# A change to a kernel

A Trainium2 kernel in raw Bass. Each change is traced through the code before it is run; then its result is given, and at the end why.

## The inputs

The reference program's inputs, by name, type and shape:

~~~text
x: float32 [50000, 128]
src: int32 [25000]
dst: int32 [25000]
edge_attr_4: float32 [25000, 4]
edge_attr_8: float32 [25000, 8]
edge_type_8: int32 [25000]
node_vec1: float32 [50000, 1]
node_vec1_n2: float32 [50000, 1]
L0_gnn_W: float32 [128, 128]
L1_gnn_W: float32 [2, 8, 128, 128]
L1_gnn_att_q: float32 [2, 128, 1]
L1_gnn_att_k: float32 [2, 128, 1]
L1_gnn_bias: float32 [2, 128]
L2_gnn_w1_s: float32 [32, 32]
L2_gnn_w1_v: float32 [32, 32]
L2_gnn_Wfc1: float32 [8, 64]
L2_gnn_Wfc2: float32 [64, 128]
L2_gnn_w2_s: float32 [2, 32, 32]
L2_gnn_w2_v: float32 [2, 32, 32]
L3_gnn_ln_g: float32 [128]
L3_gnn_ln_b: float32 [128]
L3_gnn_W1: float32 [128, 128]
L3_gnn_a1s: float32 [4, 32]
L3_gnn_a1d: float32 [4, 32]
L3_gnn_b1: float32 [128]
L3_gnn_W2: float32 [128, 128]
L3_gnn_a2s: float32 [8, 16]
L3_gnn_a2d: float32 [8, 16]
L3_gnn_b2: float32 [128]
L3_gnn_Wu: float32 [256, 128]
L3_gnn_bu: float32 [128]
~~~

## The kernel

This version passes the check below. Parts that the changes do not touch are left out, as marked.

~~~python
from collections import namedtuple
from contextlib import ExitStack
import numpy as np
import concourse.bass as bass
from concourse import mybir
F32 = mybir.dt.float32
F16 = mybir.dt.float16
I32 = mybir.dt.int32
ALU = mybir.AluOpType
ACT = mybir.ActivationFunctionType
AX = mybir.AxisListType
N, D = 50000, 128
# ... lines 13 to 15 left out
HW = J * P
EP = -(-E // 1024) * 1024
T = EP // P
W = EP // P
EROWS = E // W
HL = 512
NPAD = -(-N // HL) * HL
HR = NPAD // HL
NV = 400
NVR = N // NV
R_ = 8
# ... lines 27 to 34 left out
TABROWS = N + EP
HROWS = EP + 1
class Chain:
    def __init__(self, eng, sem, per=0, g=None):
        self.eng, self.sem, self.per, self.n, self.i, self.g = eng, sem, per, 0, None, g
# ... lines 40 to 46 left out
    def step(self, instruction):
        instruction.then_inc(self.sem, 1)
        self.n += 1
        value = self.n if self.i is None else self.i * self.per + self.n + self.base
        self.eng.wait_ge(self.sem, value)
        if self.g:
            self.eng.sem_inc(self.g.state.waits, 1)
def wait_alone(g, eng, sem, value):
    eng.wait_ge(sem, value)
    eng.sem_inc(g.state.waits, 1)
def events(g, prefix, names):
    return namedtuple("Events", names)(*[g.sem(prefix + n) for n in names])
class State:
    def __init__(self):
        self.sems, self.runs, self.waits, self.msg = [], 0, None, None
def edges_copy(nc, g):
    ctx = ExitStack()
    s_pad, s_in, s_copy, s_v, s_flag, s_pe = (g.sem("ec_" + n) for n in ("pad", "in", "copy", "v", "flag", "pe"))
    with ctx:
# ... lines 66 to 93 left out
        def _(v):
            v.memset(one[:, 0, :], float(127 * HL))
            v.memset(one[:, 1, :], float(N))
# ... lines 97 to 99 left out
            v.memset(ends[0:1, 1:2], float(N + 1)).then_inc(s_pad, 1)
            c = Chain(v, s_v)
# ... lines 102 to 113 left out
def edges_sorted(nc, g):
# ... lines 115 to 118 left out
    s_row, s_taken, s_tri, s_col, s_v, s_place, s_read, s_put = (
        g.sem("ep_" + n) for n in ("row", "taken", "tri", "col", "v", "place", "read", "put"))
    with ctx:
# ... lines 122 to 139 left out
        def _(sp):
            with if_unsorted(g, sp):
# ... lines 142 to 146 left out
                def body(i, base, n):
                    wait_alone(g, sp, s_read, i + 1)
                    for k, a in enumerate((g.src, g.dst, g.typ)):
                        sp.dma_start(lists[0:n, k:k + 1], a[bass.ds(base, n)].unsqueeze(1)).then_inc(s_col, 16)
                    sp.dma_start(a4[0:n, :], g.attr4[bass.ds(base, n), :]).then_inc(s_col, 16)
                    sp.dma_start(a8[0:n, :], g.attr8[bass.ds(base, n), :]).then_inc(s_col, 16)
                tiles(sp, body)
        @block.gpsimd
        def _(pool):
            with if_unsorted(g, pool):
# ... lines 157 to 162 left out
                def body(i, base, n):
                    wait_alone(g, pool, s_place, i + 1)
                    wait_alone(g, pool, s_col, i * 80 + 80)
                    for dest, rows in outs:
                        k = 1 if dest is g.dst_s else 0
                        pool.indirect_dma_start(dest, bass.IndirectOffsetOnAxis(ap=place[0:n, k:k + 1], axis=0), rows[0:n, :], None).then_inc(s_put, 16)
# ... lines 169 to 172 left out
        def _(v):
            with if_unsorted(g, v):
# ... lines 175 to 179 left out
                c = Chain(v, s_v, 4 + 2 * CUT)
                def body(i, base, n):
                    c.turn(i)
                    block_ = row[0:n, bass.ds(base, n)]
# ... lines 184 to 194 left out
def dense_identity(nc, g):
    ctx = ExitStack()
    s_i = g.sem("s_ident")
# ... lines 198 to 225 left out
def edges_in(nc, g):
    ctx = ExitStack()
    s_load, s_vec, s_back, s_v, s_wide, s_pe = (g.sem("ei_" + n) for n in ("load", "vec", "back", "v", "wide", "pe"))
# ... lines 229 to 232 left out
    with ctx:
# ... lines 234 to 259 left out
        def _(v):
            c = Chain(v, s_v)
# ... lines 262 to 270 left out
            v.tensor_scalar(vec[:, SRC_C, :], vec[:, SRC_H, :], float(N - 1), None, ALU.min)
            v.tensor_scalar(vec[:, DST_C, :], nearf[:, 1, :], float(N - 1), None, ALU.min)
            c.step(v.tensor_scalar(real[:, :], nearf[:, 1, :], float(N), None, ALU.is_lt))
# ... lines 274 to 288 left out
def degrees(nc, g):
    ctx = ExitStack()
    PER = 8
    s_all, s_cmp, s_mm, s_out, s_v, s_z, s_deg = (g.sem("dg_" + n) for n in ("all", "cmp", "mm", "out", "v", "z", "deg"))
    with ctx:
# ... lines 294 to 297 left out
        lo1 = sb("dg_lo1", [P, PER, HL], F16)
        hi1 = sb("dg_hi1", [P, PER, P], F16)
# ... lines 300 to 309 left out
        def _(v):
            v.memset(zh[:, :], 0.0).then_inc(s_z, 1)
            c = Chain(v, s_v)
# ... lines 313 to 316 left out
            v.sem_inc(s_cmp, PER)
            with v.Fori(0, T // PER) as i:
                for k in range(PER):
                    v.wait_ge(s_mm, i * PER + k + 1)
                    v.tensor_scalar(hi1[:, k, :], g.iota_lo[:, 0:P], part[:, 0, bass.ds(i * PER + k, 1)], None, ALU.is_equal)
                    v.tensor_scalar(lo1[:, k, :], g.iota_lo[:, :], part[:, 1, bass.ds(i * PER + k, 1)], None,
# ... lines 323 to 326 left out
        def _(pe):
            pe.wait_ge(s_z, 1)
            pe.matmul(ps[:, :], zh[:, 0:P], zh[:, :], start=True, stop=False)
            pe.sem_inc(s_mm, PER)
            with pe.Fori(0, T // PER) as i:
                for k in range(PER):
                    pe.wait_ge(s_cmp, i * PER + PER + k + 1)
                    pe.matmul(ps[:, :], hi1[:, k, :], lo1[:, k, :], start=False, stop=False).then_inc(s_mm, 1)
            pe.matmul(ps[:, :], zh[:, 0:P], zh[:, :], start=False, stop=True).then_inc(s_all, 1)
def node_info(nc, g):
    ctx = ExitStack()
    s_in, s_a, s_z, s_row, s_out = (g.sem("ni_" + n) for n in ("in", "a", "z", "row", "out"))
    with ctx:
# ... lines 340 to 344 left out
        def _(sp):
            for k, a in ((0, g.deg_s[0:N]), (2, g.vec1[:, 0]), (3, g.vec2[:, 0])):
# ... lines 347 to 351 left out
        def _(a):
            a.preload_act_table_set("natural_log_exp_and_others")
            a.wait_ge(s_in, 48)
            a.activation(cols[:, 0, :], cols[:, 0, :], ACT.Ln).then_inc(s_a, 1)
            a.wait_ge(s_a, 1)
            a.activation(cols[:, 0, :], cols[:, 0, :], ACT.Exp, scale=-0.5).then_inc(s_a, 1)
        @block.vector
        def _(v):
            v.memset(cols[:, 1, :], 0.0).then_inc(s_z, 1)
            v.wait_ge(s_z, 1)
            v.wait_ge(s_a, 2)
            v.wait_ge(s_in, 48)
            v.tensor_copy(rows[:, :, :].rearrange("p w k -> p k w"), cols[:, :, :]).then_inc(s_row, 1)
def edge_columns(nc, g):
    ctx = ExitStack()
    s_v = g.sem("cl_v")
    with ctx:
# ... lines 369 to 371 left out
        def _(v):
            c = Chain(v, s_v)
# ... lines 374 to 380 left out
            for dest, base, other in ((g.row_x, N, 0), (g.row_h, 0, EP)):
# ... lines 382 to 389 left out
def weights(nc, g):
    ctx = ExitStack()
    s_ld, s_z, s_zd, s_big, s_bl, s_pe, s_v, s_a, s_d, s_w = (g.sem("wt_" + n) for n in ("ld", "z", "zd", "big", "bl", "pe", "v", "a", "d", "w"))
    with ctx:
# ... lines 394 to 419 left out
        S, V = MUL, 3 * MUL
        pieces = [(g.w1big_s[0:S, 0:S], g.L2_w1_s), (g.w2big_s[0:S, 0:S], g.L2_w2_s[0, :, :]),
                  (g.w2big_s[S:2 * S, 0:S], g.L2_w2_s[1, :, :])]
        for i in range(3):
            at = lambda rows, base: rows[base:base + V, S:S + V].rearrange("(u a) (w b) -> a b u w", a=3, b=3)[i, i, :, :]
            pieces += [(at(g.w1big_s, S), g.L2_w1_v), (at(g.w2big_s, 2 * S), g.L2_w2_v[0, :, :]),
                       (at(g.w2big_s, 2 * S + V), g.L2_w2_v[1, :, :])]
# ... lines 427 to 446 left out
        def _(v):
# ... lines 448 to 450 left out
            c = Chain(v, s_v)
# ... lines 452 to 466 left out
        def _(pe):
# ... lines 468 to 473 left out
            pe.wait_ge(s_v, 2)
            for n in range(16):
                last = pe.matmul(pm[:, 0, n:n + 1], wT[:, n, :], g.att_q[:, n // R_:n // R_ + 1], start=True, stop=True)
            last.then_inc(s_pe, 1)
            for k in range(2):
                last = pe.matmul(pm[:, 0, 16:16 + 2 * NH], wT[:, 16 + k, :], att[:, k, :], start=(k == 0), stop=(k == 1))
            last.then_inc(s_pe, 1)
            for k in range(2):
                pe.matmul(pm[:, 1, 0:P], ones[:, :], g.wu[:, k, :], start=(k == 0), stop=(k == 1))
            pe.matmul(pm[0:1, 1, P:2 * P], g.b1_col[:, 0:1], g.ident[:, :], start=True, stop=True).then_inc(s_pe, 1)
def stats(v, c, g, x4, st, mv, done):
    for j in range(J):
        last = v.bn_stats(st[:, j, :], x4[:, j, :])
    c.step(last)
    v.sem_inc(g.state.waits, 1)
    for j in range(J):
        last = v.bn_aggr(mv[:, j, :], st[:, j, :])
    last.then_inc(done, 1)
def rstd(a, g, c, mv, rs, done):
    c.step(a.activation(rs[:, :], mv[:, :, 1], ACT.Ln, bias=g.eps_ln[:, :]))
    a.activation(rs[:, :], rs[:, :], ACT.Exp, scale=-0.5).then_inc(done, 1)
def normalise(v, x4, mv, rs, y4, done):
    for j in range(J):
        last = v.tensor_scalar(y4[:, j, :], x4[:, j, :], mv[:, j, 0:1], rs[:, j:j + 1], ALU.subtract, ALU.mult)
    last.then_inc(done, 1)
def transpose4(pe, g, ps, y4, done):
    for j in range(J):
        last = pe.transpose(ps[:, j * P:(j + 1) * P], y4[:, j, :], g.ident[:, :])
    last.then_inc(done, 1)
def four(t):
    return t.rearrange("p (j f) -> p j f", j=J)
def node_dense(nc, g):
    by = Cut(4)
    H, SUP = by.H, by.size
    ctx = ExitStack()
    names = "st rs ya t1 e1 yy ss ssw ri q r2 x1 z sz rz nm hh sh rh nn t2 e2 o eo u ou zz zh fo".split()
    ev = events(g, "nd_", names)
    s_v, s_a, s_p, s_q, l_i, w_i = (g.sem("nd_" + n) for n in ("v", "a", "p", "pq", "li", "wi"))
    l_x, l_d, w_1, w_o = ([g.sem(f"nd_{n}{h}") for h in range(H)] for n in ("lx", "ld", "w1", "wo"))
    with ctx:
        sb = lambda n, s, d=F32: ctx.enter_context(nc.sbuf_tensor("nd_" + n, s, d))
        each_part = lambda n, s: [sb(f"{n}{h}", s) for h in range(H)]
        x, y, junk, x1, z, hh, n_, ot, et = (each_part(n, [P, J, P]) for n in ("x", "y", "junk", "x1", "z", "hh", "n", "ot", "et"))
        aT, nT = each_part("aT", [P, HW]), each_part("nT", [P, HW])
        eo, ro, u = (each_part(n, [P, 2, HW]) for n in ("eo", "ro", "u"))
        st, mv, stz, mvz, sth, mvh = (each_part(n, [P, J, 6 if n[:2] == "st" else 2]) for n in ("st", "mv", "stz", "mvz", "sth", "mvh"))
        rs, rz, rh, nm, ss, ssw, ri, q, deg, inv = (each_part(n, [P, J]) for n in ("rs", "rz", "rh", "nm", "ss", "ssw", "ri", "q", "deg", "inv"))
        pO = [ctx.enter_context(nc.psum_tensor(f"nd_pO{h}", [P, 2, HW], F32)) for h in range(H)]
        block = ctx.enter_context(nc.Block())
        FULL = N // SUP
        TURNS = FULL + 1
        PUTS = 5
        PER_PUT, PER = T // PUTS, T // (TURNS - PUTS)
        assert PER_PUT * PUTS == T and PER * (TURNS - PUTS) == T
        put_now, no_now = sb("put_now", [P, PER_PUT], I32), sb("no_now", [P, PER_PUT])
        slot = sb("slot", [P, 2, PER, 4])
        at_src, at_dst = sb("at_src", [P, PER], I32), sb("at_dst", [P, PER], I32)
        EARLY, LATE = (0, 1), (2, 3)
        def sweep(chain, eng, turn):
            nobody = (0, ())
            turn((0, EARLY), nobody, nobody)
            turn((0, LATE), (0, EARLY), nobody)
            with eng.Fori(0, FULL) as i:
                if chain:
                    chain.turn(i)
                turn((i + 1, EARLY), (i, LATE), (i, EARLY))
                turn((i + 1, LATE), (i + 1, EARLY), (i, LATE))
            if chain:
                chain.turn(FULL)
            turn(nobody, (FULL, LATE), (FULL, EARLY))
            turn(nobody, nobody, (FULL, LATE))
        def rows(a, base, h):
            return a[bass.ds(base, SUP), :].rearrange("(p j) f -> p j f", j=H * J)[:, h * J:(h + 1) * J, :]
        @block.sync
        def _(sp):
            def load(base, part, i=None):
                for h in part:
# ... lines 551 to 553 left out
                    sp.dma_start(deg[h][:, :], g.deg_s[bass.ds(base, SUP)].rearrange("(p j) -> p j", j=H * J)[:, h * J:(h + 1) * J]).then_inc(l_d[h], 16)
# ... lines 555 to 561 left out
                        sp.dma_start(rows(table, base, h), x1[h][:, :, :]).then_inc(w_1[h], 16)
            def store_result(i, base, part):
                if i is FULL and part is EARLY:
                    for k in range(H):
                        wait_alone(g, sp, w_o[k], 16 * FULL)
                for h in part:
                    wait_alone(g, sp, ev.fo, by.now(i, h))
                    sp.dma_start(rows(g.out, base, h), ot[h][:, :, :]).then_inc(w_o[h], 16)
            def body(i, base, base1, base2):
                if base1 is not None:
                    load(base1, LATE, i)
                store_x1(i, base, LATE)
                store_result(i, base, EARLY)
                if base2 is not None:
                    load(base2, EARLY, i + 1)
                if base1 is not None:
                    store_x1(FULL if base2 is None else i + 1, base1, EARLY)
                store_result(i, base, LATE)
            load(0, EARLY)
            load(0, LATE)
            load(SUP, EARLY, 0)
            store_x1(0, 0, EARLY)
            with sp.Fori(0, FULL - 2) as i:
                body(i, i * SUP, i * SUP + SUP, i * SUP + 2 * SUP)
            last = N - SUP
            body(FULL - 2, (FULL - 2) * SUP, (FULL - 1) * SUP, last)
            body(FULL - 1, (FULL - 1) * SUP, last, None)
            body(FULL, last, None, None)
            for h in range(H):
                sp.wait_ge(w_1[h], 32 * (FULL + 1))
                sp.wait_ge(w_o[h], 16 * (FULL + 1))
        @block.gpsimd
        def _(pool):
            by.credit(pool, ev.zh)
            info = g.info_s.rearrange("(n k) o -> n (k o)", k=4)
            def hidden(i):
                for h in range(H):
                    pool.wait_ge(ev.hh, by.now(i, h))
                    pool.tensor_tensor(z[h][:, :, :], z[h][:, :, :], hh[h][:, :, :], ALU.add).then_inc(ev.zz, 1)
                    pool.wait_ge(ev.zz, by.before(i, h))
                    pool.tensor_tensor(z[h][:, :, :], z[h][:, :, :], g.bu_rows[:, :].unsqueeze(1).broadcast_to([P, J, P]), ALU.add).then_inc(ev.zh, 1)
            c = Chain(pool, s_p, 2, g)
            with pool.Fori(0, PUTS) as i:
                c.turn(i)
# ... lines 606 to 611 stand in the diff
                wait_alone(g, pool, w_i, i * 16 * PER_PUT + 16 * PER_PUT)
            c = Chain(pool, s_q, 4, g)
            with pool.Fori(0, TURNS - PUTS) as i:
                c.turn(i)
                c.step(pool.tensor_copy(at_src[:, :], g.src_c[:, bass.ds(i * PER, PER)]))
# ... lines 617 to 622 stand in the diff
                wait_alone(g, pool, l_i, i * 32 * PER + 32 * PER)
                c.step(pool.tensor_copy(g.by_src[:, bass.ds(i * PER, PER), :], slot[:, 0, :, :]))
                c.step(pool.tensor_copy(g.by_dst[:, bass.ds(i * PER, PER), :], slot[:, 1, :, :]))
        @block.vector
        def _(v):
            by.credit(v, ev.st, ev.ya, ev.ssw, ev.q, ev.x1, ev.z, ev.sz, ev.nm, ev.sh, ev.nn, ev.u, ev.fo)
            c = Chain(v, s_v, 7 * H)
            def x_stats(i, part):
                for h in part:
                    v.wait_ge(l_x[h], 16 * i + 16)
                    stats(v, c, g, x[h], st[h], mv[h], ev.st)
            def x_normed(i, part):
                for h in part:
                    v.wait_ge(ev.rs, by.now(i, h))
                    v.wait_ge(ev.t1, by.before(i, h))
                    normalise(v, x[h], mv[h], rs[h], y[h], ev.ya)
            def squares_scaled(i, part):
                for h in part:
                    v.wait_ge(l_d[h], 16 * i + 16)
                    c.step(v.reciprocal(inv[h][:, :], deg[h][:, :]))
                    v.wait_ge(ev.ss, by.now(i, h))
                    c.step(v.tensor_tensor(ssw[h][:, :], ss[h][:, :], inv[h][:, :], ALU.mult))
                    c.step(v.tensor_tensor(ssw[h][:, :], ssw[h][:, :], inv[h][:, :], ALU.mult))
                    v.tensor_scalar(ssw[h][:, :], ssw[h][:, :], 1e-30, None, ALU.max).then_inc(ev.ssw, 1)
            def tanh_scale(i, part):
                for h in part:
                    v.wait_ge(ev.ri, by.now(i, h))
                    c.step(v.scalar_tensor_tensor(q[h][:, :], ri[h][:, :], 1e12, inv[h][:, :], ALU.min, ALU.mult))
                    v.tensor_scalar(q[h][:, :], q[h][:, :], 2.0, None, ALU.mult).then_inc(ev.q, 1)
            def x_after(i, part):
                for h in part:
                    v.wait_ge(ev.r2, by.now(i, h))
                    v.wait_ge(w_1[h], 32 * i)
                    v.scalar_tensor_tensor(x1[h][:, :, :], x[h][:, :, :], 1.0, et[h][:, :, :], ALU.add, ALU.subtract).then_inc(ev.x1, 1)
                    v.wait_ge(ev.x1, by.now(i, h))
# ... lines 658 to 698 left out
        def _(a):
            a.preload_act_table_set("natural_log_exp_and_others")
            c = Chain(a, s_a, 6 * H)
# ... lines 702 to 815 left out
class Cut:
# ... lines 817 to 844 left out
    def span(self, i, h):
        return bass.ds(i * self.size + h * HW, HW)
    def tiles(self, i, h):
        return bass.ds(i * self.H * J + h * J, J)
    def edge_rows(self, a, base, i, h):
        return a[bass.ds(i * self.size + base + h * HW, HW), :].rearrange("(j p) f -> p j f", p=P)
# ... lines 851 to 857 left out
def gather(pool, table, index, dest, done):
    for j in range(J):
        pool.indirect_dma_start(dest[:, j, :], None, table, bass.IndirectOffsetOnAxis(ap=index[:, j:j + 1], axis=0)).then_inc(done, 16)
def layer0_edges(nc, g):
    by = Cut(4)
    H = by.H
    ctx = ExitStack()
    names = "st sd rs rd ys yd ts td gs gd sc yy ss ssw ri q r2 x1 sx rx yx tx hx pq pe".split()
    ev = events(g, "e0_", names)
    s_v, s_a, s_p, s_0 = g.sem("e0_v"), g.sem("e0_a"), g.sem("e0_p"), g.sem("e0_zero")
    l_s, l_d, l_k, w_x, w_q = ([g.sem(f"e0_{n}{h}") for h in range(H)] for n in ("ls", "ld", "lk", "wx", "wq"))
    with ctx:
        sb, each_part, bank = by.allocators(nc, ctx, "e0_")
        xs, xd, y, yx, junk, et, x1 = (each_part(n, [P, J, P]) for n in ("xs", "xd", "y", "yx", "junk", "et", "x1"))
        yd = each_part("yd", [P, J, P])
        keep, gT, dT, hT = (each_part(n, [P, HW]) for n in ("keep", "gT", "dT", "hT"))
        agg = each_part("agg", [P, HW])
        at_s, at_d = each_part("at_s", [P, J], I32), each_part("at_d", [P, J], I32)
        st, mv, sd, md, sx, mx = (each_part(n, [P, J, 6 if n[0] == "s" else 2]) for n in ("st", "mv", "sd", "md", "sx", "mx"))
        rs, rd, rx, ns, nd, ss, ssw, ri, q = (each_part(n, [P, J]) for n in ("rs", "rd", "rx", "ns", "nd", "ss", "ssw", "ri", "q"))
        pq = each_part("pq", [R_, HW])
        pS = pY = pQ = bank("pS")
        pD = pX = bank("pD")
        block = ctx.enter_context(nc.Block())
        @block.sync
        def _(sp):
            def load(i, part):
                for h in part:
                    wait_alone(g, sp, ev.sc, by.before(i, h))
                    sp.dma_start(keep[h][:, :], by.row_part(g.keep_s, i, h)).then_inc(l_k[h], 16)
            def store(i, part):
                for h in part:
                    wait_alone(g, sp, ev.x1, by.now(i, h))
                    sp.dma_start(by.edge_rows(g.tab_a, N, i, h), x1[h][:, :, :]).then_inc(w_x[h], 16)
                for h in part:
                    wait_alone(g, sp, ev.pe, by.now(i, h))
                    sp.dma_start(g.pq_s[:, by.span(i, h)], pq[h][:, :]).then_inc(w_q[h], 16)
            by.sweep_ahead(sp, load, store)
            for h in range(H):
                sp.wait_ge(w_x[h], 16 * by.turns(h))
                sp.wait_ge(w_q[h], 16 * by.turns(h))
        @block.gpsimd
        def _(pool):
            c = Chain(pool, s_p, 2 * H, g)
            def body(i, part):
                c.turn(i)
# ... lines 904 to 913 stand in the diff
        def _(v):
            by.credit(v, ev.st, ev.sd, ev.ys, ev.yd, ev.sc, ev.ssw, ev.q, ev.x1, ev.sx, ev.yx)
            v.memset(agg[H - 1][:, HW - 1:HW], 0.0).then_inc(s_0, 1)
            v.wait_ge(s_0, 1)
            c = Chain(v, s_v, 8 * H)
            def body(i, part):
                c.turn(i)
                for h in part:
                    v.wait_ge(l_s[h], 64 * i + 64)
                    stats(v, c, g, xs[h], st[h], mv[h], ev.st)
                for h in part:
                    v.wait_ge(l_d[h], 64 * i + 64)
                    stats(v, c, g, xd[h], sd[h], md[h], ev.sd)
                for h in part:
                    tiles = by.tiles(i, h)
                    v.wait_ge(ev.rs, by.now(i, h))
                    c.step(v.tensor_tensor(ns[h][:, :], rs[h][:, :], g.norm_src[:, tiles], ALU.mult))
                    v.wait_ge(ev.ts, by.before(i, h))
                    normalise(v, xs[h], mv[h], ns[h], y[h], ev.ys)
                for h in part:
                    tiles = by.tiles(i, h)
                    v.wait_ge(ev.rd, by.now(i, h))
                    c.step(v.tensor_tensor(nd[h][:, :], rd[h][:, :], g.norm_dst[:, tiles], ALU.mult))
                    v.wait_ge(ev.td, by.before(i, h))
                    normalise(v, xd[h], md[h], nd[h], yd[h], ev.yd)
                for h in part:
                    v.wait_ge(ev.gs, by.now(i, h))
                    v.wait_ge(l_k[h], 16 * i + 16)
                    v.wait_ge(ev.yy, by.before(i, h))
                    v.wait_ge(ev.sc, by.now(i, h) - 1)
                    v.tensor_tensor_scan(agg[h][:, :], keep[h][:, :], gT[h][:, :], agg[h - 1][:, HW - 1:HW], ALU.mult, ALU.add).then_inc(ev.sc, 1)
                for h in part:
# ... lines 946 to 967 left out
        def _(a):
            a.preload_act_table_set("natural_log_exp_and_others")
            c = Chain(a, s_a, 6 * H)
            by.credit(a, ev.rs, ev.rd, ev.gs, ev.gd, ev.ss, ev.ri, ev.r2, ev.rx, ev.hx, ev.pe)
            def body(i, part):
# ... lines 973 to 1008 left out
                for h in part:
                    a.wait_ge(ev.tx, by.now(i, h))
                    a.wait_ge(ev.pq, by.before(i, h))
                    a.activation(hT[h][:, :], pX[h][:, :], ACT.Relu).then_inc(ev.hx, 1)
                for h in part:
                    a.wait_ge(ev.pq, by.now(i, h))
                    a.wait_ge(w_q[h], 16 * i)
                    a.activation(pq[h][:, :], pQ[h][0:R_, :], ACT.Copy).then_inc(ev.pe, 1)
            by.sweep(a, body)
        @block.tensor
        def _(pe):
            by.credit(pe, ev.ts, ev.td, ev.yy, ev.tx, ev.pq)
            def body(i, part):
# ... lines 1022 to 1041 left out
                for h in part:
                    pe.wait_ge(ev.hx, by.now(i, h))
                    pe.wait_ge(ev.r2, by.now(i, h))
                    pe.matmul(pQ[h][0:R_, :], g.wq[:, 0:R_], hT[h][:, :], start=True, stop=True).then_inc(ev.pq, 1)
            by.sweep(pe, body)
def relations(nc, g, layer):
    by = Cut(4)
# ... lines 1049 to 1053 left out
    s_v, s_a, s_p = g.sem(pre + "v"), g.sem(pre + "a"), g.sem(pre + "p")
    l_s, l_t, w_k = ([g.sem(f"{pre}{n}{h}") for h in range(H)] for n in ("ls", "lt", "wk"))
    table, index = (g.tab_a, g.row_x) if layer == 0 else (g.h_tab, g.row_h)
    with ctx:
        sb, each_part, bank = by.allocators(nc, ctx, pre)
        xs, y = each_part("xs", [P, J, P]), each_part("y", [P, J, P])
        hT, typ = each_part("hT", [P, HW]), each_part("typ", [P, HW])
        NM = 4
        masked = sb("masked", [P, NM, HW])
        at_s = each_part("at_s", [P, J], I32)
        st, mv, rs = each_part("st", [P, J, 6]), each_part("mv", [P, J, 2]), each_part("rs", [P, J])
        kq = each_part("kq", [1, HW])
        pM = bank("pM")
        pS = pK = bank("pS")
        block = ctx.enter_context(nc.Block())
        @block.sync
        def _(sp):
            def load(i, part):
                for h in part:
                    wait_alone(g, sp, ev.mk, (i * H + h + 1) * R_)
                    sp.dma_start(typ[h][:, :], by.row_part(g.vec_s[4, :], i, h)).then_inc(l_t[h], 16)
            def store(i, part):
                for h in part:
                    wait_alone(g, sp, ev.ke, by.now(i, h))
                    sp.dma_start(g.kq_s[by.span(i, h)].unsqueeze(0), kq[h][:, :]).then_inc(w_k[h], 16)
            by.sweep_ahead(sp, load, store)
            for h in range(H):
                sp.wait_ge(w_k[h], 16 * by.turns(h))
        @block.gpsimd
        def _(pool):
            c = Chain(pool, s_p, H, g)
            def body(i, part):
                c.turn(i)
# ... lines 1087 to 1092 stand in the diff
        def _(v):
            by.credit(v, ev.st, ev.ys)
            v.sem_inc(ev.mk, H * R_)
            c = Chain(v, s_v, H if layer == 0 else 0)
            def body(i, part):
                c.turn(i)
                if layer == 0:
                    for h in part:
                        v.wait_ge(l_s[h], 64 * i + 64)
                        stats(v, c, g, xs[h], st[h], mv[h], ev.st)
                    for h in part:
                        v.wait_ge(ev.rs, by.now(i, h))
                        v.wait_ge(ev.ts, by.before(i, h))
                        normalise(v, xs[h], mv[h], rs[h], y[h], ev.ys)
                for h in part:
                    v.wait_ge(ev.hT, by.now(i, h))
                    v.wait_ge(l_t[h], 16 * i + 16)
                    for r in range(R_):
                        n = h * R_ + r
                        v.wait_ge(ev.mm, i * H * R_ + n + 1)
                        v.scalar_tensor_tensor(masked[:, n % NM, :], typ[h][:, :], float(r), hT[h][:, :], ALU.is_equal,
                                               ALU.mult).then_inc(ev.mk, 1)
            by.sweep(v, body)
        @block.scalar
        def _(a):
            a.preload_act_table_set("natural_log_exp_and_others")
            c = Chain(a, s_a, H)
            by.credit(a, ev.rs, ev.hT, ev.om, ev.ke)
            def body(i, part):
                if layer == 0:
                    c.turn(i)
# ... lines 1124 to 1139 left out
        def _(pe):
            by.credit(pe, ev.ts, ev.kq)
            pe.sem_inc(ev.mm, NM)
            def body(i, part):
                for h in part:
                    if layer == 0:
                        pe.wait_ge(ev.ys, by.now(i, h))
                    else:
                        pe.wait_ge(l_s[h], 64 * i + 64)
# ... lines 1149 to 1160 left out
class Segments:
    def __init__(self, nc, ctx, g, prefix, most):
# ... lines 1163 to 1167 left out
        self.ends_done, self.turned, self.row_done, self.back = (g.sem(prefix + n) for n in ("e", "t", "r", "b"))
# ... lines 1169 to 1175 left out
    def scan(self, v, c, kind, K, out, data):
        g, n = self.g, self.calls
        self.calls += 1
        mask, total, op0, op1, zero = dict(sum=(g.keep_w, 0, ALU.mult, ALU.add, 0.0), max=(g.keepneg_w, 1, ALU.add, ALU.max, -BIG),
# ... lines 1180 to 1215 left out
def edge_softmax(nc, g, layer):
    ctx = ExitStack()
    pre = f"s{layer}_"
    s_in, s_v, s_l, s_p, s_out = (g.sem(pre + n) for n in ("in", "v", "l", "p", "out"))
    with ctx:
        sb = lambda n, s: ctx.enter_context(nc.sbuf_tensor(pre + n, s, F32))
        pq, pb = sb("pq", [P, R_, W]), sb("pb", [P, R_, W])
# ... lines 1223 to 1226 left out
        def _(sp):
            for r in range(R_):
                sp.dma_start(pq[:, r, :], wide(g.pq_s[r, :])).then_inc(s_in, 16)
            sp.dma_start(kq[:, :], wide(g.kq_s)).then_inc(s_in, 16)
            sp.wait_ge(s_out, 1)
            sp.dma_start(wide(g.alpha_s), al[:, :]).then_inc(s_p, 16)
            sp.wait_ge(s_p, 16)
        @block.vector
        def _(v):
            c = Chain(v, s_v)
            seg.prepare(v, c)
            v.wait_ge(s_in, 16 * (R_ + 1))
            c.step(v.tensor_tensor(pq[:, :, :], pq[:, :, :], each(g.last_w, R_), ALU.mult))
            seg.scan(v, c, "back", R_, lambda k: pb[:, k, :], lambda k: pq[:, k, :])
            for r in range(R_):
                last = v.scalar_tensor_tensor(pq[:, r, :], g.typ_w[:, :], float(r), pb[:, r, :], ALU.is_equal, ALU.mult)
            c.step(last)
            for r in range(R_):
                c.step(v.tensor_tensor(kq[:, :], kq[:, :], pq[:, r, :], ALU.add))
# ... lines 1246 to 1251 left out
            seg.scan(v, c, "sum", 1, lambda k: tot[:, :], lambda k: logit[:, :])
# ... lines 1253 to 1265 left out
def aggregate(nc, g, layer):
    by = Cut(4)
# ... lines 1268 to 1270 left out
    ev = events(g, pre, "wt sc hT tr ro pq pe".split())
    s_0 = g.sem(pre + "zero")
    l_a, l_k, l_x, w_r, w_q = ([g.sem(f"{pre}{n}{h}") for h in range(H)] for n in ("la", "lk", "lx", "wr", "wq"))
    with ctx:
# ... lines 1275 to 1279 left out
        else:
            pq = each_part("pq", [R_, HW])
        pT, pQ = bank("pT"), bank("pQ")
        table, first = (g.h_tab, 0) if layer == 0 else (g.tab_a, N)
        block = ctx.enter_context(nc.Block())
        @block.sync
        def _(sp):
            def load(i, part):
                for h in part:
# ... lines 1289 to 1291 left out
                    if layer:
                        wait_alone(g, sp, ev.ro, by.before(i, h))
                        sp.dma_start(x1[h][:, :, :], by.edge_rows(g.tab_a, N, i, h)).then_inc(l_x[h], 16)
            def store(i, part):
                for h in part:
                    wait_alone(g, sp, ev.ro, by.now(i, h))
                    sp.dma_start(by.edge_rows(table, first, i, h), rows[h][:, :, :]).then_inc(w_r[h], 16)
                    if not layer:
                        wait_alone(g, sp, ev.pe, by.now(i, h))
                        sp.dma_start(g.pq_s[:, by.span(i, h)], pq[h][:, :]).then_inc(w_q[h], 16)
# ... lines 1302 to 1331 left out
        def _(a):
# ... lines 1333 to 1335 left out
            def body(i, part):
                for h in part:
                    a.wait_ge(ev.sc, by.now(i, h))
                    a.wait_ge(ev.tr, by.before(i, h))
                    if not layer:
                        a.wait_ge(ev.pq, by.before(i, h))
                    a.activation(hT[h][:, :], agg[h][:, :], ACT.Relu, bias=g.b1_col[:, layer:layer + 1]).then_inc(ev.hT, 1)
                if not layer:
                    for h in part:
# ... lines 1345 to 1347 left out
                        a.wait_ge(ev.pq, by.now(i, h))
                        a.wait_ge(w_q[h], 16 * i)
                        a.activation(pq[h][:, :], pQ[h][0:R_, :], ACT.Copy).then_inc(ev.pe, 1)
            by.sweep(a, body)
        @block.tensor
        def _(pe):
            by.credit(pe, ev.tr, ev.pq)
            def body(i, part):
                for h in part:
# ... lines 1357 to 1359 left out
                    if layer == 0:
                        pe.wait_ge(ev.pe, by.before(i, h))
                        pe.matmul(pQ[h][0:R_, :], g.wq[:, R_:2 * R_], hT[h][:, :], start=True, stop=True).then_inc(ev.pq, 1)
            by.sweep(pe, body)
def interaction(nc, g):
    by = Cut(4)
    H = by.H
    ctx = ExitStack()
    names = "xx st rs ys ts hT ff at ac hd si hi ww wc y4 mm tm mc ll sc tb x3".split()
    ev = events(g, "i_", names)
    s_v, s_a, s_p, s_0 = (g.sem("i_" + n) for n in ("v", "a", "p", "zero"))
    l_s, l_8, l_4, l_k, l_x, w_x = ([g.sem(f"i_{n}{h}") for h in range(H)] for n in ("ls", "l8", "l4", "lk", "lx", "wx"))
    c_in = float(1 / np.sqrt(NSC))
    V3 = 3 * MUL
    with ctx:
# ... lines 1375 to 1379 left out
        a8T, sg, hid = each_part("a8T", [NSC, HW]), each_part("sg", [HID, HW]), each_part("hid", [HID, HW])
        m, mT = each_part("m", [P, J, 2 * P]), each_part("mT", [P, 2, HW])
        t02, t1, g3, r3 = each_part("t02", [P, J, 2, MUL]), each_part("t1", [P, J, MUL]), each_part("g3", [P, J, V3]), each_part("r3", [P, J, MUL])
        at_s = each_part("at_s", [P, J], I32)
        pA8 = pH = pW = pL = bank("pW")
        pT = pF = pR = bank("pT")
        block = ctx.enter_context(nc.Block())
        @block.sync
        def _(sp):
            def load(i, part):
                for h in part:
                    wait_alone(g, sp, ev.at, by.before(i, h))
                    sp.dma_start(a8[h][:, :, :], by.edge_rows(g.attr8_s, 0, i, h)).then_inc(l_8[h], 16)
                    wait_alone(g, sp, ev.y4, by.before(i, h))
                    sp.dma_start(a4[h][:, :, :], by.edge_rows(g.attr4_s, 0, i, h)).then_inc(l_4[h], 16)
                    wait_alone(g, sp, ev.sc, by.before(i, h))
                    sp.dma_start(keep[h][:, :], by.row_part(g.keep_s, i, h)).then_inc(l_k[h], 16)
                for h in part:
                    wait_alone(g, sp, ev.x3, by.before(i, h))
                    sp.dma_start(x2[h][:, :, :], by.edge_rows(g.tab_a, N, i, h)).then_inc(l_x[h], 16)
            def store(i, part):
                for h in part:
                    wait_alone(g, sp, ev.x3, by.now(i, h))
                    sp.dma_start(by.edge_rows(g.tab_b, N, i, h), x3[h][:, :, :]).then_inc(w_x[h], 16)
            by.sweep_ahead(sp, load, store)
            for h in range(H):
                sp.wait_ge(w_x[h], 16 * by.turns(h))
        @block.gpsimd
        def _(pool):
            c = Chain(pool, s_p, H, g)
            def body(i, part):
                c.turn(i)
# ... lines 1412 to 1417 stand in the diff
        def _(v):
            by.credit(v, ev.xx, ev.st, ev.ys, ev.hi, ev.y4, ev.mm, ev.sc, ev.x3)
            v.memset(agg[H - 1][:, HW - 1:HW], 0.0).then_inc(s_0, 1)
            v.wait_ge(s_0, 1)
            c = Chain(v, s_v, 5 * H)
            def body(i, part):
                c.turn(i)
                for h in part:
                    tiles = by.tiles(i, h)
                    v.wait_ge(l_s[h], 64 * i + 64)
                    c.step(v.tensor_copy(nohas[h][:, :], g.nohas[:, tiles]))
                    for j in range(J):
                        last = v.scalar_tensor_tensor(x[h][:, j, :], g.b1_rows[:, :], nohas[h][:, j:j + 1], raw[h][:, j, :], ALU.mult, ALU.add)
                    last.then_inc(ev.xx, 1)
                    v.wait_ge(ev.xx, by.now(i, h))
                    stats(v, c, g, x[h], st[h], mv[h], ev.st)
                for h in part:
                    v.wait_ge(ev.rs, by.now(i, h))
                    v.wait_ge(ev.ts, by.before(i, h))
                    normalise(v, x[h], mv[h], rs[h], y[h], ev.ys)
                for h in part:
                    v.wait_ge(ev.si, by.now(i, h))
                    v.scalar_tensor_tensor(hid[h][:, :], pH[h][0:HID, :], c_in, sg[h][:, :], ALU.mult, ALU.mult).then_inc(ev.hi, 1)
                for h in part:
                    tiles = by.tiles(i, h)
                    v.wait_ge(l_4[h], 16 * i + 16)
                    v.tensor_tensor(ya[h][:, :, :], a4[h][:, :, :], g.vec_src[:, tiles].unsqueeze(2).broadcast_to([P, J, 4]), ALU.mult).then_inc(ev.y4, 1)
                    v.wait_ge(ev.y4, by.now(i, h))
                    v.wait_ge(ev.wc, by.now(i, h))
                    v.wait_ge(ev.ff, by.now(i, h))
                    v.wait_ge(ev.tm, by.before(i, h))
# ... lines 1449 to 1481 left out
        def _(a):
            a.preload_act_table_set("natural_log_exp_and_others")
            c = Chain(a, s_a, 3 * H)
            by.credit(a, ev.rs, ev.hT, ev.ac, ev.si, ev.wc, ev.mc)
            def body(i, part):
                c.turn(i)
                for h in part:
                    a.wait_ge(ev.at, by.now(i, h))
# ... lines 1490 to 1515 left out
        def _(pe):
            by.credit(pe, ev.ts, ev.ff, ev.at, ev.hd, ev.ww, ev.tm, ev.ll, ev.tb)
            def body(i, part):
                for h in part:
# ... lines 1520 to 1523 left out
                    last.then_inc(ev.at, 1)
# ... lines 1525 to 1556 left out
def gat_rows(nc, g):
    by = Cut(3)
    H = by.H
    ctx = ExitStack()
    names = "xx st rs nm hh sh rh ys ts nT at ae ba nd".split()
    ev = [events(g, f"q{s}_", names) for s in range(2)]
    s_v, s_a, s_p = (g.sem("q_" + n) for n in ("v", "a", "p"))
    l_s, w_a, w_n, w_b = ([[g.sem(f"q{s}_{n}{h}") for h in range(H)] for s in range(2)] for n in ("ls", "wa", "wn", "wb"))
    with ctx:
        sb, each_part, bank = by.allocators(nc, ctx, "q_")
        side = lambda n, s, d=F32: [each_part(f"{n}{k}_", s, d) for k in range(2)]
        raw, hh, y = side("raw", [P, J, P]), side("hh", [P, J, P]), side("y", [P, J, P])
        x = each_part("x", [P, J, P])
        st, mv, sh, mh = side("st", [P, J, 6]), side("mv", [P, J, 2]), side("sh", [P, J, 6]), side("mh", [P, J, 2])
        rs, rh, nm = side("rs", [P, J]), side("rh", [P, J]), side("nm", [P, J])
# ... lines 1572 to 1576 left out
        xx = [x, raw[1]]
        block = ctx.enter_context(nc.Block())
        turns = lambda part: [(s, h) for s in range(2) for h in part]
        @block.sync
        def _(sp):
            def load(i, part):
                for h in part:
                    wait_alone(g, sp, ev[1].ba, by.before(i, h))
                    wait_alone(g, sp, ev[1].hh, by.before(i, h))
                    sp.dma_start(raw[1][h][:, :, :], by.edge_rows(g.tab_b, N, i, h)).then_inc(l_s[1][h], 16)
            def store(i, part):
                for h in part:
                    wait_alone(g, sp, ev[1].ba, by.now(i, h))
                    sp.dma_start(by.edge_rows(g.base_s, 0, i, h), base[h][:, :, :]).then_inc(w_b[1][h], 16)
                for h in part:
                    wait_alone(g, sp, ev[1].nT, by.now(i, h))
                    sp.dma_start(g.ndt_s[:, by.span(i, h)], ndT[h][:, :]).then_inc(w_n[1][h], 16)
                for s, h in turns(part):
                    wait_alone(g, sp, ev[s].ae, by.now(i, h))
                    rows = g.att_s[0:NH, :] if s == 0 else g.att_s[NH:3 * NH, :]
                    sp.dma_start(rows[:, by.span(i, h)], att[s][h][:, :]).then_inc(w_a[s][h], 16)
            by.sweep_ahead(sp, load, store)
            for h in range(H):
                for w in (w_b[1][h], w_n[1][h], w_a[0][h], w_a[1][h]):
                    sp.wait_ge(w, 16 * by.turns(h))
        @block.gpsimd
        def _(pool):
            c = Chain(pool, s_p, 2 * H, g)
            by.credit(pool, ev[1].ba)
            def body(i, part):
                c.turn(i)
# ... lines 1608 to 1613 stand in the diff
                    wait_alone(g, pool, w_b[1][h], 16 * i)
                    c.step(pool.tensor_tensor(base[h][:, :, :], raw[1][h][:, :, :], hh[1][h][:, :, :], ALU.add))
                    pool.tensor_tensor(base[h][:, :, :], base[h][:, :, :], g.bu_rows[:, :].unsqueeze(1).broadcast_to([P, J, P]), ALU.add).then_inc(ev[1].ba, 1)
            by.sweep(pool, body)
        @block.vector
        def _(v):
            for s in range(2):
                by.credit(v, ev[s].xx, ev[s].st, ev[s].nm, ev[s].sh, ev[s].ys)
            c = Chain(v, s_v, 5 * H)
            def body(i, part):
                c.turn(i)
                for s, h in turns(part):
                    if s == 0:
                        tiles = by.tiles(i, h)
                        v.wait_ge(l_s[0][h], 64 * i + 64)
                        c.step(v.tensor_copy(nohas[h][:, :], g.nohas[:, tiles]))
                        v.wait_ge(ev[0].hh, by.before(i, h))
                        for j in range(J):
                            last = v.scalar_tensor_tensor(x[h][:, j, :], g.b1_rows[:, :], nohas[h][:, j:j + 1], raw[0][h][:, j, :], ALU.mult, ALU.add)
                        last.then_inc(ev[0].xx, 1)
                        v.wait_ge(ev[0].xx, by.now(i, h))
                    else:
                        v.wait_ge(l_s[1][h], 16 * i + 16)
                    stats(v, c, g, xx[s][h], st[s][h], mv[s][h], ev[s].st)
                for s, h in turns(part):
                    v.wait_ge(ev[s].rs, by.now(i, h))
                    v.scalar_tensor_tensor(nm[s][h][:, :], mv[s][h][:, :, 0], -1.0, rs[s][h][:, :], ALU.mult, ALU.mult).then_inc(ev[s].nm, 1)
                for s, h in turns(part):
                    v.wait_ge(ev[s].hh, by.now(i, h))
                    stats(v, c, g, hh[s][h], sh[s][h], mh[s][h], ev[s].sh)
                for s, h in turns(part):
# ... lines 1645 to 1649 left out
        def _(a):
            a.preload_act_table_set("natural_log_exp_and_others")
            c = Chain(a, s_a, 4 * H)
            for s in range(2):
                by.credit(a, ev[s].rs, ev[s].hh, ev[s].rh, ev[s].nT, ev[s].ae)
            def body(i, part):
# ... lines 1656 to 1670 left out
                for s, h in turns(part):
                    wait_alone(g, a, ev[s].ts, by.now(i, h))
                    if s:
                        a.wait_ge(w_n[1][h], 16 * i)
                        a.wait_ge(ev[1].at, by.before(i, h))
                    dest = ndT[h][:, :] if s else g.state.msg[:, by.span(i, h)]
                    a.activation(dest, pT[s][h][:, :], ACT.Identity, scale=g.ln_g[:, :], bias=g.ln_b[:, :]).then_inc(ev[s].nT, 1)
                for s, h in turns(part):
                    a.wait_ge(ev[s].at, by.now(i, h))
# ... lines 1680 to 1683 left out
        def _(pe):
            for s in range(2):
                by.credit(pe, ev[s].ts, ev[s].at)
            def body(i, part):
# ... lines 1688 to 1691 left out
                for s, h in turns(part):
# ... lines 1693 to 1696 left out
                    pe.matmul(pA[s][h][0:M, :], g.wa[:, 0:M], rhs, start=True, stop=True).then_inc(ev[s].at, 1)
            by.sweep(pe, body)
def head_softmax(nc, g):
    ctx = ExitStack()
    s_in, s_v, s_l, s_p, s_out = (g.sem("h_" + n) for n in ("in", "v", "l", "p", "out"))
    with ctx:
# ... lines 1703 to 1710 left out
        def _(sp):
# ... lines 1712 to 1714 left out
            for k in range(NH):
                sp.dma_start(wide(g.alpha3_s[k, :]), a_[:, 2 * NH + k, :]).then_inc(s_p, 16)
                sp.dma_start(wide(g.alpha3_s[NH + k, :]), a_[:, k, :]).then_inc(s_p, 16)
            sp.wait_ge(s_p, 2 * NH * 16)
        @block.vector
        def _(v):
            c = Chain(v, s_v)
# ... lines 1722 to 1736 left out
            seg.scan(v, c, "sum", NH, of(a_, 1), of(a_, 0))
# ... lines 1738 to 1753 left out
def gat_out(nc, g):
    by = Cut(2)
# ... lines 1756 to 1759 left out
    s_v, s_p, s_0 = (g.sem("o_" + n) for n in ("v", "p", "zero"))
    l_a, l_k, l_n, l_b, w_o = ([g.sem(f"o_{n}{h}") for h in range(H)] for n in ("la", "lk", "ln", "lb", "wo"))
    with ctx:
# ... lines 1763 to 1785 left out
        def _(pool):
            c = Chain(pool, s_p, H, g)
            def body(i, part):
                c.turn(i)
                for h in part:
                    c.step(pool.tensor_copy(at_o[h][:, :], g.put[:, by.tiles(i, h)]))
                    wait_alone(g, pool, ev.ot, by.now(i, h))
                    for j in range(J):
                        pool.indirect_dma_start(g.out, bass.IndirectOffsetOnAxis(ap=at_o[h][:, j:j + 1], axis=0), ot[h][:, j, :], None,
                                                bounds_check=N - 1, oob_is_err=False).then_inc(w_o[h], 16)
# ... lines 1796 to 1799 left out
        def _(v):
# ... lines 1801 to 1803 left out
            c = Chain(v, s_v, H)
# ... lines 1805 to 1882 left out
def shared(nc, ctx, inputs):
    state = State()
    def sem(name):
        state.sems.append(nc.alloc_semaphore(name=name))
        return state.sems[-1]
    sb = lambda n, s, d=F32: ctx.enter_context(nc.sbuf_tensor(n, s, d))
    have = dict(inputs, state=state, sem=sem)
# ... lines 1890 to 1903 left out
    for name, shape, dt in (
            ("src_s", [EP, 1], I32), ("dst_s", [EP + 2, 1], I32), ("typ_s", [EP, 1], I32), ("vec_s", [5, EP], F32), ("keep_s", [EP], F32),
            ("deg_s", [NPAD], F32), ("info_s", [N * 4, 1], F32), ("w1big_s", [P, P], F32), ("w2big_s", [2 * P, P], F32),
# ... lines 1907 to 1912 left out
def run(nc, g, stage, *args):
    outer, g.state.sems = g.state.sems, []
    g.state.runs += 1
    g.state.waits = g.sem(f"waits{g.state.runs}")
# ... lines 1917 to 1947 left out
def kernel(**inputs):
# ... lines 1949 to 1958 left out
    out = nc.dram_tensor("out_0", (N, D), _mybir.dt.float32, kind="ExternalOutput").ap()
# ... lines 1960 to 1962 left out
~~~

## The check

Each version is built for the chip and then run in the instruction-level simulator with its race detector on. The run must end, and the outputs must be finite and agree with the reference within bounds. A version can fail by a data race, a semaphore race, a deadlock, NaN or inf, wrong values, a read of memory that it has not written, or a refusal by the build. The simulator fills memory that was never written with NaN and refuses most reads of bytes that still belong to an earlier tile. The race detector takes semaphore waits and drains, with what follows from them, as order. Queue order serves between TensorE's matmuls and transposes, except in the row-tile case below; on another engine it does not order a compute instruction's write after an earlier compute instruction's read, whatever the distance. It also counts as data races, when nothing orders them, two engines on one PSUM bank and 32-partition quadrant, reads included; two matmuls from different row tiles of one tiling mode into one bank and quadrant; and two Pool instructions in which different Q7 cores both read or both write the same 16 partitions, the cores being counted from each operand's start partition. A wait on an engine's compute instruction covers its earlier compute instructions. Most reads of SBUF or PSUM bytes last written under another tensor's name are refused, padding included.

## Change 1, to the kernel above

~~~diff
--- before.py
+++ after.py
@@ -606,6 +606,8 @@
                 c.step(pool.tensor_copy(put_now[:, :], g.put_info[:, bass.ds(i * PER_PUT, PER_PUT)]))
                 c.step(pool.tensor_copy(no_now[:, :], g.edge_no[:, bass.ds(i * PER_PUT, PER_PUT)]))
                 for k in range(PER_PUT):
+                    if k >= 8 and k % 4 == 0:
+                        wait_alone(g, pool, w_i, i * 16 * PER_PUT + 16 * (k - 4))
                     pool.indirect_dma_start(g.info_s, bass.IndirectOffsetOnAxis(ap=put_now[:, k:k + 1], axis=0),
                                             no_now[:, k:k + 1], None, bounds_check=4 * N - 1, oob_is_err=False).then_inc(w_i, 16)
                 hidden(i)
@@ -617,6 +619,8 @@
                 c.step(pool.tensor_copy(at_dst[:, :], g.dst_c[:, bass.ds(i * PER, PER)]))
                 for k in range(PER):
                     for side, at in enumerate((at_src, at_dst)):
+                        if k >= 4 and k % 2 == 0 and side == 0:
+                            wait_alone(g, pool, l_i, i * 32 * PER + 32 * (k - 2))
                         pool.indirect_dma_start(slot[:, side, k, :], None, info,
                                                 bass.IndirectOffsetOnAxis(ap=at[:, k:k + 1], axis=0)).then_inc(l_i, 16)
                 hidden(i + PUTS)
@@ -904,10 +908,14 @@
                 for h in part:
                     wait_alone(g, pool, ev.ys, by.before(i, h))
                     c.step(pool.tensor_copy(at_s[h][:, :], g.src_c[:, by.tiles(i, h)]))
+                    if h:
+                        wait_alone(g, pool, l_s[h - 1], 64 * i + 64)
                     gather(pool, g.x, at_s[h], xs[h], l_s[h])
                 for h in part:
                     wait_alone(g, pool, ev.x1, by.before(i, h))
                     c.step(pool.tensor_copy(at_d[h][:, :], g.dst_c[:, by.tiles(i, h)]))
+                    if h:
+                        wait_alone(g, pool, l_d[h - 1], 64 * i + 64)
                     gather(pool, g.x, at_d[h], xd[h], l_d[h])
             by.sweep(pool, body)
         @block.vector
@@ -1087,6 +1095,8 @@
                 for h in part:
                     wait_alone(g, pool, ev.ys if layer == 0 else ev.ts, by.before(i, h))
                     c.step(pool.tensor_copy(at_s[h][:, :], index[:, by.tiles(i, h)]))
+                    if h:
+                        wait_alone(g, pool, l_s[h - 1], 64 * i + 64)
                     gather(pool, table, at_s[h], xs[h], l_s[h])
             by.sweep(pool, body)
         @block.vector
@@ -1412,6 +1422,8 @@
                 for h in part:
                     wait_alone(g, pool, ev.xx, by.before(i, h))
                     c.step(pool.tensor_copy(at_s[h][:, :], g.row_x[:, by.tiles(i, h)]))
+                    if h:
+                        wait_alone(g, pool, l_s[h - 1], 64 * i + 64)
                     gather(pool, g.tab_a, at_s[h], raw[h], l_s[h])
             by.sweep(pool, body)
         @block.vector
@@ -1608,6 +1620,8 @@
                 for h in part:
                     wait_alone(g, pool, ev[0].xx, by.before(i, h))
                     c.step(pool.tensor_copy(at_s[h][:, :], g.row_x[:, by.tiles(i, h)]))
+                    if h:
+                        wait_alone(g, pool, l_s[0][h - 1], 64 * i + 64)
                     gather(pool, g.tab_b, at_s[h], raw[0][h], l_s[0][h])
                 for h in part:
                     wait_alone(g, pool, ev[1].hh, by.now(i, h))
~~~

### Trace

1. Hunks in order.
- Hunk 1 (node_dense, Pool, PUTS loop): inside the `k` loop of scatters into `g.info_s`, at `k >= 8 and k % 4 == 0`, it adds a wait on `w_i` for `i * 16 * PER_PUT + 16 * (k - 4)`.
- Hunk 2 (node_dense, Pool, second loop): inside the gathers into `slot`, at even `k >= 4` and `side == 0`, it adds a wait on `l_i` for `i * 32 * PER + 32 * (k - 2)`.
- Hunk 3 (layer0_edges, Pool): for `h > 0`, waits on `l_s[h - 1]` and on `l_d[h - 1]` for `64 * i + 64`, each before a `gather`.
- Hunk 4 (relations, Pool): the same on `l_s[h - 1]`.
- Hunk 5 (interaction, Pool): the same on `l_s[h - 1]`.
- Hunk 6 (gat_rows, Pool): the same on `l_s[0][h - 1]`.
No buffer, bank, shape or compute operand changes. Each `wait_alone` also adds `eng.sem_inc(g.state.waits, 1)`.

2. Sizes for hunks 1 and 2. `E` stands in a left-out line. `EP` is a multiple of 1024, so `T = EP // P` is a multiple of 8. The asserts `PER_PUT * PUTS == T` and `PER * (TURNS - PUTS) == T`, with H = 4, FULL = 50000 // 2048 = 24 (HW taken as 512, J = 4, as `64 * i + 64` per gather implies), TURNS = 25 and PUTS = 5, make T a multiple of 40. With T = 400 as an example, PER_PUT = 80 and PER = 20; the added waits exist in the build for any T of 120 or more (PER_PUT = 24, PER = 6). A graph over N = 50000 nodes is expected to be well above that.

3. Hunk 1, first trip, i = 0. For k = 0..7 eight scatters are issued, each ending in `.then_inc(w_i, 16)`, with no wait among them. At k = 8 the new wait asks `w_i >= 64`. Issued so far: 8 x 16 = 128. Which increments make up the 64? The code intends scatters 0..3. The eight are all in flight on one semaphore, issued from Pool through the software descriptor path. The Trainium skill's DMA page says that each of 16 engines posts its own +1, that two DMAs through one engine are not ordered in their writes, and that nothing orders DMAs across engines. So 64 can be made of scatters 0..3, or of parts of all eight. Nothing in the code separates the cases.

4. The next trip of the same loop, k = 12: scatters 8..11 have been issued, 12 x 16 = 192 in all, and the wait asks for 128. Even if the first wait meant scatters 0..3, scatters 4..11 are still open and any four-scatter quantity of increments among them suffices. At k = 76 (PER_PUT = 80), 76 issued give 1216 and the wait asks 1152; the same four-scatter window stays open. Only the old line after `hidden(i)`, `wait_alone(g, pool, w_i, i * 16 * PER_PUT + 16 * PER_PUT)`, asks for the whole: 80 x 16 = 1280 of 1280. For i = 1 the base is 1280, and because that full wait has passed, the ambiguity begins afresh at k = 8 with 1344 wanted and 1408 issued.

5. Does anything make the partial wait harmless? For data, yes: nothing after it relies on scatters 0..3 having landed. `put_now` and `no_now` are rewritten only in the next trip, after the full wait. So no wrong data comes of it. But the check counts a semaphore race separately: a wait that different increments can meet. The same skill page warns of exactly this arithmetic, two DMAs in flight sharing a semaphore, and asks for one semaphore per in-flight slot. Here eight share `w_i`.

6. Could the queue close it, all scatters being from one Pool queue? The page says descriptors on one engine's queue start in order, and a semaphore write lands after that engine's earlier writes; but the 16 engines run independently. A fast engine can post +1 for scatter 5 before a slow one posts for scatter 0. Order on the issuing queue therefore does not fix which increments count.

7. Hunk 2, i = 0. For k = 0..3 both sides are issued: 8 gathers, 128 on `l_i`. At k = 4, side 0, the wait asks 32 x 2 = 64. Half of what is in flight meets it; the same fault. At k = 6: 12 issued, 192, wanted 128. At k = 18: 36 issued, 576, wanted 512. The closing full wait is `i * 32 * PER + 32 * PER`, and the copies out of `slot` come after it, so the data remain ordered.

8. Hunk 3. In layer0_edges at h = 1, i = 0: `gather` for h = 0 issued 4 DMAs of 16 on `l_s[0]`, total 64; the wait asks 64. That is everything issued on that semaphore, so only one set of increments meets it. At a middle turn i = 5 the total is 384 and the wait asks 384. Could the gather of turn i + 1 already be on `l_s[0]`? It comes later in Pool's own program, behind this wait. `l_d` behaves the same.

9. Could hunk 3 hang? The wait needs DMAs that Pool issued earlier in program order, if parts run in ascending order; `by.sweep` itself is among the lines left out. If a part begins at h = 2, `l_s[1]` of turn i must have been issued in an earlier part of that turn, as EARLY = (0, 1) and LATE = (2, 3) in node_dense suggest. An issued gather waits for no engine, so the wait ends.

10. Hunks 4 to 6 repeat that pattern. In relations, `l_s[h - 1]` gets 64 per turn from `gather(pool, table, at_s[h], xs[h], l_s[h])`, 64 wanted at i = 0. Interaction does the same with `raw[h]`. In gat_rows `l_s[0][h - 1]` is the gathers' semaphore; the direct loads use `l_s[1][h]`, at 16 per turn, and do not mix with it.

11. The side effect of `wait_alone`: `eng.sem_inc(g.state.waits, 1)`. No printed line waits on `g.state.waits`, and the Chain counts (`per` of 2 and 4 in node_dense) are raised only by `step`, which the hunks do not call. Space and operands are untouched.

12. Weighing. Hunks 3 to 6 wait for the complete issued total and look sound. Hunks 1 and 2 wait for a partial total of several DMAs in flight on one semaphore. The memory accesses keep their order, so a data race or wrong values are not expected; the ambiguity itself is what the detector should report, first at the `w_i >= 64` wait in node_dense. What remains uncertain is whether the detector treats DMAs of one Pool queue as completing in order.

Verdict before the run: it fails with a semaphore race (chance of passing: 17 in 100).

### Result

The version failed with a semaphore race.

~~~text
SemaphoreRace: Pool (I-1354) waits for semaphore $135 nd_wi >= 64, which can be met by Pool (I-1325) (incremented it to 16), Pool (I-1328) (incremented it to 32), Pool (I-1331) (incremented it to 48), Pool (I-1334) (incremented it to 64) and also by Pool (I-1337) (incremented it to 80), Pool (I-1340) (incremented it to 96), Pool (I-1343) (incremented it to 112), Pool (I-1346) (incremented it to 128): on hardware the wait may pass after either.
~~~

## Trying a fix

Steps 3 and 4 found it: `nd_wi >= 64` at k = 8 faces eight open scatters, counted to 64 by I-1334 and 128 by I-1346. Step 7 shows hunk 2's same slip. Each added wait must ask for everything issued; every eighth DMA keeps eight in flight.

~~~diff
--- before.py
+++ after.py
@@ -607,6 +607,6 @@
                 c.step(pool.tensor_copy(no_now[:, :], g.edge_no[:, bass.ds(i * PER_PUT, PER_PUT)]))
                 for k in range(PER_PUT):
-                    if k >= 8 and k % 4 == 0:
-                        wait_alone(g, pool, w_i, i * 16 * PER_PUT + 16 * (k - 4))
+                    if k >= 8 and k % 8 == 0:
+                        wait_alone(g, pool, w_i, i * 16 * PER_PUT + 16 * k)
                     pool.indirect_dma_start(g.info_s, bass.IndirectOffsetOnAxis(ap=put_now[:, k:k + 1], axis=0),
                                             no_now[:, k:k + 1], None, bounds_check=4 * N - 1, oob_is_err=False).then_inc(w_i, 16)
@@ -620,6 +620,6 @@
                 for k in range(PER):
                     for side, at in enumerate((at_src, at_dst)):
-                        if k >= 4 and k % 2 == 0 and side == 0:
-                            wait_alone(g, pool, l_i, i * 32 * PER + 32 * (k - 2))
+                        if k >= 4 and k % 4 == 0 and side == 0:
+                            wait_alone(g, pool, l_i, i * 32 * PER + 32 * k)
                         pool.indirect_dma_start(slot[:, side, k, :], None, info,
                                                 bass.IndirectOffsetOnAxis(ap=at[:, k:k + 1], axis=0)).then_inc(l_i, 16)
~~~

At k = 8 the scatters have issued 128 and the wait asks 128; at k = 4 the gathers have issued 8 x 16 = 128 and the wait asks 32 x 4. Later increments follow the wait in Pool's program, so each count has one meaning and is reachable. The closing waits are unchanged. The remaining risk is a fault in hunks 3 to 6, whose `by.sweep` is left out; their full totals make one unlikely. Chance of passing: 90 in 100.

The patched version passed the check.

The run confirms that full totals on `w_i` and `l_i` clear the race; it was not run on a chip. The patch cures the fault but adds more order than needed: each wait drains all eight DMAs, so the overlap across groups is given up. "Each added wait must ask for everything issued" is too strong: a semaphore per group would serve too. Hunks 3 to 6 passed along, untested alone.

## Why change 1 failed

The rule comes from the message: a wait may not be open to two sets of increments. The DMA page of the Trainium skill supplies the mechanism: the engines finish independently, and each posts its own +1. Before the change, only the full waits after `hidden(i)` used these counts.

On a chip (not run) the wait can really pass early, but no data depends on it: `put_now` and `no_now` are rewritten only after the full wait, and the passing kernel had no partial wait at all. As far as the code shows, only the checker objects.

The trace in hindsight. The forecast was right, by the right cause. Step 3 decided it. The result settles the doubt in step 12 about Pool queue order, as step 6 had argued: one issuing queue does not fix which increments count. Step 7's `l_i` fault is not named by the message and no run tested it alone; the arithmetic is the same, and the patched version mends both. Step 2's T = 400 was an example, and step 9 rested on the left-out `by.sweep`. The waits of steps 8 to 10 stand unchanged in the patched version.

To carry over. When a wait is added in the middle of a run of DMAs, compare its value with everything already issued on that semaphore: if DMAs still in flight on it carry that total past the value, and nothing orders the uncounted ones after the counted ones, the wait names no particular ones. An uncounted DMA is safe if it is issued after this wait, or after an earlier wait that already covered the counted ones. Otherwise wait for the full total, or give each in-flight group its own semaphore.
